# A change to a kernel

A Trainium2 kernel in raw Bass. Each change is traced through the code before it is run; then its result is given, and at the end why.

## The inputs

From the reference program:

~~~python
kernel_name = 'mk_adaln_d1_jaxref_r8_43ea11'
~~~

The reference program's inputs, by name, type and shape:

~~~text
L0_attn_x: float32 [4, 512, 256]
L0_attn_wq: float32 [256, 256]
L0_attn_wk: float32 [256, 64]
L0_attn_wv: float32 [256, 64]
L0_attn_wo: float32 [256, 256]
L0_ffn_gate_w: float32 [16, 256]
L0_ffn_expert_up_w: float32 [16, 352, 256]
L0_ffn_expert_down_w: float32 [16, 256, 176]
L0_ffn_shared_up_w: float32 [704, 256]
L0_ffn_shared_down_w: float32 [256, 352]
L0_c: float32 [4, 256]
L0_wmod: float32 [256, 1536]
~~~

## The kernel

This version passes the check below. Parts that the changes do not touch are left out, as marked.

~~~python
from contextlib import ExitStack
import numpy as np
import concourse.bass as bass
from concourse import mybir
P = 128
ALU = mybir.AluOpType
ACT = mybir.ActivationFunctionType
AX = mybir.AxisListType
F32 = mybir.dt.float32
I32 = mybir.dt.int32
U32 = mybir.dt.uint32
BF16 = mybir.dt.bfloat16
B, T, D = 4, 512, 256
NH, NKV, HD = 32, 8, 8
REP = NH // NKV
DC = D // P
QT = T // P
NT = B * QT
GH = NKV // 2
HH = NH // 2
E, I = 16, 176
G, TOPG, TOPK = 4, 2, 4
I1 = I - P
SCHUNKS = (P, P, 2 * I - 2 * P)
PARTS = 3
PR = PARTS * PARTS * HD
KR = PR + PARTS
EPS = 1e-5
# ... lines 29 to 36 stand in the diff
SCALE = float(HD) ** -0.5
SA, CA, GA, SB, CB, GB = (DC * n for n in range(6))
HALVES = 2 * B
GROUPS = [(q, kt) for q in range(QT) for kt in (q, *range(q))]
NG = len(GROUPS)
E_TOT = NG * GH
FIRST = {q: GROUPS.index((q, q)) for q in range(QT)}
S_HEADS = {0: 4, 1: 2, 2: 1, 3: 1}
S_PAIRS = {q: HH // (2 * S_HEADS[q]) for q in range(QT)}
S_BASE = {q: sum(S_PAIRS[k] for k in range(q)) for q in range(QT)}
S_TOT = sum(S_PAIRS.values())
WEIGH = {n: (1, n + 8) if n < 2 else (0, n - 2) for n in range(NG)}
LEAVE = {1: (1, 3), 2: (0, 0), 4: (0, 1), 7: (0, 2)}
SLOTS = 4
QBUF = 3
def adaln_block(nc, x, wq, wk, wv, wo, gate_t, up_t, down_t, shared_up_t, shared_down_t, c_t, wmod, out):
    q_parts = nc.dram_tensor("q_parts", (B, 2, PARTS, HD, HH * T), BF16, kind="Internal").ap()
    k_parts = nc.dram_tensor("k_parts", (B, PARTS, 2, HD, GH * T), BF16, kind="Internal").ap()
    mod_rows = nc.dram_tensor("mod_rows", (B, 4 * D), F32, kind="Internal").ap()
# ... lines 56 to 60 left out
    with ExitStack() as ctx:
        def sb(name, shape, dt=F32):
            return ctx.enter_context(nc.sbuf_tensor(name, shape, dt))
        def sem(name):
            return ctx.enter_context(nc.semaphore(name))
        bank = ctx.enter_context(nc.psum_tensor("bank", [P, 8, 512], F32))
        ident = sb("ident", [P, P])
# ... lines 68 to 72 left out
        counts = sb("counts", [P, 3 * E + 2 * TILES + 1])
# ... lines 74 to 83 left out
        def region(start):
            place = [start]
            def take(*dims, dt=F32):
                n = int(np.prod(dims))
                words = n // 2 if dt == BF16 else n
                piece = arena[:, place[0]:place[0] + words]
                place[0] += words
                assert place[0] <= arena.shape[1]
                if dt != F32:
                    piece = piece.bitcast(dt)
                names = "abcd"[:len(dims)]
                return piece.rearrange(f"p ({' '.join(names)}) -> p {' '.join(names)}", **dict(zip(names, dims)))
            return take
        take = region(0)
# ... lines 98 to 101 left out
        take = region(23552)
        ws_up = take(DC, 4 * I)
# ... lines 104 to 106 left out
        V_AT, O_AT = 30369, 34465
        take = region(V_AT)
# ... lines 109 to 119 left out
        take = region(0)
        wmod_sb = take(DC, 6 * D)
        parts = [take(3, PARTS, T, dt=BF16) for i in range(2)]
        take = region(26001)
        hT = [take(DC, T) for i in range(2)]
        res = take(3, T)
        wq_sb = take(DC, D)
        wk_sb = take(DC, NKV * HD)
        wv_sb = take(DC, NKV * HD)
        c_sb = take(DC, B)
        sc_sb = take(DC, B)
        take = region(O_AT)
        xn = take(QT, D)
        row_mod = take(4, D)
        row_abs = take(2, D)
        row_sgn = take(2, D)
        counts_i = take(3 * E + 2 * TILES + 1).bitcast(I32)
        take = region(0)
        y_back = take(B, 2, QT, D)
        take = region(0)
        w_up = take(E, DC, 2 * I)
        w_down = [take(E, D) for c in range(2)]
        h2T = [take(DC, T) for b in range(B)]
        h2T = [h2T[1], h2T[2], h2T[0], h2T[3]]
        take = region(V_AT)
# ... lines 145 to 156 stand in the diff
        norm_mv = sb("norm_mv", [P, NT, 2])
        norm_sd = sb("norm_sd", [P, NT])
        norm_rs = sb("norm_rs", [P, NT])
        rt = sb("rt", [P, 8, QT, E])
        sel_bf = sb("sel_bf", [P, QT, E], BF16)
        taken = sb("taken", [P, E])
        slot_f = sb("slot_f", [P, QT, TOPK])
        minus_half = sb("minus_half", [P, QT])
        slots = sb("slots", [P, NT, TOPK], U32)
        few = sb("few", [P, 8, E])
        big = sb("big", [P, QT, TOPK, E])
        tab = big[0:1].rearrange("p a b c -> p (a b c)")[:, 0:3 * TILES].rearrange("p (a t) -> p a t", a=3)
        totals = sb("totals", [P, 64])[:, :]
        inverse = sb("inverse", [P, 64])[:, :]
        best = sb("best", [P, QT, 8])
        chosen = sb("chosen", [P, QT, 8], U32)
        more = [sb(f"more{i}", [P, QT, G, G], BF16) for i in range(2)]
        pad_row = sb("pad_row", [1, E], I32)
        tile_row = sb("tile_row", [1, TILES], I32)
        tile_expert = sb("tile_expert", [1, TILES], I32)
        names = """norm2 y_mm added norm_st norm_mv centred inverse_sd spread2 rows_turned turned w_in wm_in wg_in c_in wo_in
# ... lines 178 to 180 left out
            lg_done soft exp_l route chain pchain inverted p_ready numbered gate_in ws_up_in wu_in wd_in wd_zero
            ws_in filled sh_up sh_silu sh_a sh_down ys_ready ys_out0 ys_out1 y_zero subtracted sel_ready
            pos_done pos_used routed run_done table rows_out pad_out cleared tx_done xT_ready up_done silu_done
            a_ready ta_done aT_ready dn_done yo_ready extra scat0 scat1 fin out_done""".split()
        s = {n: sem(n) for n in names}
        x_in = [sem(f"x_in{b}") for b in range(B)]
        q_out = [sem(f"q_out{i}") for i in range(2)]
        q_in = [sem(f"q_in{i}") for i in range(QBUF)]
        k_in = [sem(f"k_in{i}") for i in range(QBUF)]
        nm_in = [sem("nm_in_even"), sem("nm_in_odd")]
        y_out = [sem("y_out0"), sem("y_out1")]
        y_in = [sem("y_in0"), sem("y_in1")]
        t_in = [sem("t_in0"), sem("t_in1")]
        i_out = [sem("i_out0"), sem("i_out1")]
# ... lines 195 to 199 left out
        def above(eng, signal, count):
            if count > 0:
                eng.wait_ge(signal, count)
        def layer_norm(dve, b, to):
# ... lines 204 to 213 left out
            above(dve, s["tr_done"], b)
            for i in range(QT):
                last = nc.vector.tensor_scalar(to(i), X[:, b * QT + i, :], ln_mv[:, i, 0:1], ln_rs[:, i:i + 1],
                                               ALU.subtract, ALU.mult)
# ... lines 218 to 251 left out
        def centre(dve, m, i):
            if i == 0:
                dve.wait_ge(s["norm_mv"], m + 1)
            t = m * QT + i
            nc.vector.scalar_tensor_tensor(out=rows[:, t, 0:D], in0=X[:, t, :], scalar=norm_mv[:, t, 0:1],
                                           in1=gate_bc[:, m, 3, :], op0=ALU.subtract,
                                           op1=ALU.mult).then_inc(s["centred"], 1)
        def scale_rows(dve, m, i):
            if i == 0:
                dve.wait_ge(s["inverse_sd"], m + 1)
                dve.wait_ge(s["centred"], QT * m + QT)
            t = m * QT + i
            nc.vector.scalar_tensor_tensor(out=rows[:, t, 0:D], in0=rows[:, t, 0:D], scalar=norm_rs[:, t:t + 1],
                                           in1=gate_bc[:, m, 2, :], op0=ALU.mult, op1=ALU.add).then_inc(s["norm2"], 1)
        PLACE = {}
        at_ = 0
        for name, num in (("first", E), ("k128", E), ("token", NT), ("tile", TILES),
                          ("tile128", TILES), ("partition", 1)):
            PLACE[name] = counts[:, at_:at_ + num]
            at_ += num
        ys_out = [s["ys_out0"], s["ys_out1"]]
        xt_in = [sem(f"xt_in{i}") for i in range(XT)]
        scat = [s["scat0"], s["scat1"]]
        back = [sem(f"y_back{b}") for b in range(B)]
        with nc.Block() as block:
            @block.sync
            def _(sp):
                def load_x(b):
                    sp.dma_start(X[:, b * QT:b * QT + QT, :], x[b].rearrange("(t p) d -> p t d", p=P)).then_inc(x_in[b], 16)
                def store_parts(b):
                    i = b % 2
                    sp.wait_ge(s["low_done"], b + 1)
                    sp.dma_start(q_parts[b].rearrange("h j d (n t) -> (d n) (h j) t", n=HH),
                                 parts[i][:, 0:2, :, :].rearrange("p h j t -> p (h j) t")).then_inc(q_out[i], 16)
                    sp.dma_start(k_parts[b].rearrange("j h d (g t) -> (h d g) j t", g=GH),
                                 parts[i][0:64, 2, :, :]).then_inc(q_out[i], 16)
                def load_half(u):
                    b, h, i = u // 2, u % 2, u % QBUF
                    for n in range(PARTS):
                        rows_ = slice(PARTS * HD * n, PARTS * HD * n + PARTS * HD)
                        sp.dma_start(Q[i][rows_, :, :].rearrange("p n t -> p (n t)"),
                                     q_parts[b, h].rearrange("j d m -> (j d) m")).then_inc(q_in[i], 16)
                        sp.dma_start(K[i][rows_, :, :].rearrange("p g t -> p (g t)"),
# ... lines 295 to 301 left out
                def send_values(u):
                    h = u % 2
                    sp.wait_ge(s["o_free"], QT * u + QT)
                    above(sp, y_in[h], 32 * (u // 2))
# ... lines 306 to 310 left out
                def fetch_values(u):
                    h = u % 2
                    sp.wait_ge(y_out[h], 128 * (u // 2 + 1))
                    above(sp, s["y_ready"], u)
                    if u % 2 == 0:
                        above(sp, s["x2_ready"], u)
# ... lines 317 to 372 left out
                        put_negm(u + 1, 1)
                    if u > 0:
                        spread_inverse(u - 1)
                    if u + 1 < HALVES:
                        put_negm(u + 1, 2)
                    if u == 1:
                        sp.wait_ge(s["filled"], 1)
                        zeros = fill[:, 0:D].unsqueeze(1).to_broadcast([P, NT + 1, D])
                        sp.dma_start(y_sum[1].rearrange("(t p) d -> p t d", p=P), zeros).then_inc(s["y_zero"], 16)
                        sp.dma_start(y_sum[0][NT * P:, :], fill[:, 0:D]).then_inc(s["y_zero"], 16)
                        sp.dma_start(x_rows[DUMMY:, :], fill[:, :]).then_inc(s["pad_out"], 16)
                u = HALVES - 1
                send_values(u)
                sp.wait_ge(y_out[1], 128 * B)
                sp.wait_ge(s["y_ready"], u)
                sp.dma_start(Yp[0][:, :], y_values[1].rearrange("g r d t -> (g r d) t")).then_inc(y_in[1], 16)
                sp.dma_start(Yp[1][:, :], y_totals[1].unsqueeze(1).to_broadcast([GH * REP, HD, T])).then_inc(y_in[1], 16)
                sp.wait_ge(s["av_done"], NG * HALVES)
# ... lines 391 to 398 stand in the diff
                        row = sp.value_load(pad_row[0:1, bass.ds(4 * e4 + i, 1)], min_val=0, max_val=DUMMY - P)
                        sp.dma_start(x_rows[bass.ds(row, P), :], fill[:, :]).then_inc(s["pad_out"], 16)
                sp.wait_ge(s["sh_down"], 2 * B)
                def load(t):
                    row = sp.value_load(tile_row[0:1, t:t + 1], min_val=0, max_val=DUMMY)
                    sp.dma_start(xt[t % XT], x_rows[bass.ds(row, P), :]).then_inc(xt_in[t % XT], 16)
                sp.wait_ge(s["table"], 1)
                sp.wait_ge(s["rows_out"], 16 * NT * TOPK)
                sp.wait_ge(s["pad_out"], 16 * (E + 1))
                for t in range(TILES):
                    if t >= XT:
                        sp.wait_ge(scat[t % 2], 16 * ((t - XT) // 2 + 1))
                    load(t)
                for i in range(2):
                    sp.wait_ge(scat[i], 16 * ((TILES + 1 - i) // 2))
                for b in range(B):
                    for i in range(2):
                        sp.dma_start(y_back[:, b, i], y_sum[i][b * T:b * T + T, :].rearrange("(t p) d -> p t d", p=P)
                                     ).then_inc(back[b], 16)
                for b in range(B):
                    sp.wait_ge(s["fin"], 3 * b + 3)
                    sp.dma_start(out[b].rearrange("(t p) d -> p t d", p=P),
                                 X[:, b * QT:b * QT + QT, :]).then_inc(s["out_done"], 16)
                sp.wait_ge(s["out_done"], 16 * B)
            @block.tensor
            def _(pe):
                def turn_x(b):
                    pe.wait_ge(s["xn_ready"], b + 1)
                    above(pe, s["h_ready"], DC * b)
                    for c in range(DC):
                        for i in range(QT):
                            last = nc.tensor.transpose(bank[:, c, i * P:i * P + P], xn[:, i, c * P:c * P + P], ident[:, :])
                    last.then_inc(s["tr_done"], 1)
                def project_in(b):
# ... lines 433 to 437 left out
                    above(pe, s["res1"], b - 1)
# ... lines 439 to 443 left out
                    above(pe, s["v_done"], b)
                    for i in range(QT):
                        for c in range(DC):
                            last = nc.tensor.matmul(bank[:, 5, i * 64:i * 64 + 64], h_[:, c, i * P:i * P + P],
                                                    wv_sb[:, c, :], start=(c == 0), stop=(c == DC - 1),
                                                    skip_group_check=True)
                    last.then_inc(s["qkv_done"], 1)
                    above(pe, s["res1"], b)
# ... lines 452 to 463 left out
                def scores_for_max(u, q, i):
# ... lines 465 to 471 left out
                    above(pe, s["s_free"], pair - 1)
                    for j in range(2):
                        for c in range(heads):
                            head = (2 * i + j) * heads + c
                            nc.tensor.matmul(bank[:, buf + j, c * n:c * n + n], Q[k][0:PR, head, q * P:q * P + P],
                                             K[k][0:PR, head // REP, 0:n], start=(c == 0), stop=False,
                                             skip_group_check=True)
                        view = bank[:, buf + j, 0:heads * n].rearrange("p (i n) -> p i n", i=heads)
                        last = nc.tensor.matmul(view[:, :, n - P:n], ident_bf[:, :], mask_qk[:, 0:heads, :],
                                                start=False, stop=True, skip_group_check=True)
                    last.then_inc(s["s_ready"], 1)
                def scores(u, n, g):
# ... lines 484 to 488 left out
                    if u < HALVES - 1 or j < 2:
                        above(pe, s["st_free"], tile - 1)
# ... lines 491 to 494 left out
                    nc.tensor.matmul(bank[:, score_bank(u, tile), :], K[k][0:KR, g, kt * P:kt * P + P],
                                     Q[k][0:KR, g * REP:g * REP + REP, q * P:q * P + P], start=True, stop=True,
                                     skip_group_check=True).then_inc(s["st_ready"], 1)
                def weigh_values(u, n):
                    b, h, (q, kt) = u // 2, u % 2, GROUPS[n]
                    pe.wait_ge(s["st_free"], E_TOT * u + GH * n + GH)
                    if kt == q:
                        pe.wait_ge(s["p_ready"], GH * (QT * u + q) + GH)
                        above(pe, s["o_free"], QT * u + q)
                    for g in range(GH):
                        last = nc.tensor.matmul(bank[32 * g:32 * g + 32, OBANK, :], V[:, b * QT + kt, h * GH + g, :],
                                                probs[:, (NG * u + n) % SLOTS, g, :], start=(kt == q),
                                                stop=(kt == max(q - 1, 0)), skip_group_check=True)
                    last.then_inc(s["av_done"], 1)
                def turn_max(u, q):
                    use = misc_use["turn", u, q]
                    pe.wait_ge(s["s_free"], S_TOT * u + S_BASE[q] + S_PAIRS[q])
                    above(pe, s["misc_free"], use)
                    nc.tensor.transpose(bank[0:HH, MISC, 0:P], negm[u % 2][:, q, :], ident[:, :]).then_inc(s["misc_ready"], 1)
                def project(b, w):
                    use = misc_use["project", b, w]
                    pe.wait_ge(s["y_ready"], 2 * b + 2)
                    above(pe, s["misc_free"], use)
                    for i in range(2):
                        t = (2 * w + i) * P
                        for h in range(2):
                            last = nc.tensor.matmul(bank[:, MISC, i * D:i * D + D], Y[h][:, t:t + P], wo_sb[:, h, :],
                                                    start=(h == 0 and i == 0), stop=(h == 1), skip_group_check=True)
# ... lines 523 to 556 left out
                def turn_rows2(m):
# ... lines 558 to 564 left out
                    for c in range(DC):
                        k = 2 + c if m < B - 1 else 7 - c
                        for i in range(QT):
                            last = nc.tensor.transpose(bank[:, k, i * P:i * P + P],
                                                       rows[:, m * QT + i, c * P:c * P + P], ident[:, :])
                    last.then_inc(s["rows_turned"], 1)
                def logits(m):
# ... lines 572 to 576 left out
                    for i in range(QT):
                        for c in range(DC):
                            last = nc.tensor.matmul(bank[:, MISC, i * E:i * E + E], h2T[m][:, c, i * P:i * P + P],
                                                    gate_sb[:, c, :], start=(i == 0 and c == 0), stop=(c == DC - 1),
                                                    skip_group_check=True)
                    last.then_inc(s["misc_ready"] if m < B - 1 else s["lg_done"], 1)
                def positions(m):
# ... lines 584 to 591 left out
                    nc.tensor.matmul(bank[:, k, 0:QT * E], before_bf[:, :], flat, start=True, stop=False,
                                     skip_group_check=True)
                    for i in range(1, QT):
                        nc.tensor.matmul(bank[:, k, i * E:QT * E], ones_bf[:, :], flat[:, 0:(QT - i) * E],
                                         start=False, stop=(i == QT - 1), skip_group_check=True)
                    for i in range(QT):
                        last = nc.tensor.matmul(bank[:, k, QT * E:QT * E + E], ones_bf[:, :],
                                                flat[:, i * E:i * E + E], start=False, stop=(i == QT - 1),
                                                skip_group_check=True)
# ... lines 601 to 603 left out
                for m in range(2 * DC):
                    for c in range(DC):
                        last = nc.tensor.matmul(bank[:, 7, m * B:m * B + B], wmod_sb[:, c, m * P:m * P + P],
                                                sc_sb[:, c, :], start=(c == 0), stop=(c == DC - 1),
                                                skip_group_check=True)
# ... lines 609 to 635 left out
                def shared_up(n, k):
# ... lines 637 to 640 left out
                    for i in range(2):
                        c0 = i * 2 * I + k * P
# ... lines 643 to 646 left out
                def shared_down(n, h):
                    pe.wait_ge(s["sh_a"], 3 * n + 3)
                    above(pe, s["ys_ready"], 2 * n - 1 + h if n else 0)
# ... lines 650 to 656 left out
                    for i in range(2):
                        tok = (2 * h + i) * P
                        for k, w in enumerate(SCHUNKS):
                            last = nc.tensor.matmul(bank[:, 7 - h, i * D:i * D + D], aT[n % 2][0:w, k, tok:tok + P],
                                                    ws_down[0:w, k, :], start=(i == 0 and k == 0), stop=(k == 2),
                                                    skip_group_check=True)
                    last.then_inc(s["sh_down"], 1)
                def project_last(w):
# ... lines 665 to 669 left out
                    for i in range(2):
                        t = (2 * w + i) * P
                        for h in range(2):
                            last = nc.tensor.matmul(bank[:, 7 - w, i * D:i * D + D], Y[h][:, t:t + P], wo_sb[:, h, :],
                                                    start=(h == 0 and i == 0), stop=(h == 1), skip_group_check=True)
# ... lines 675 to 701 left out
                    shared_down(n, 1)
                pe.wait_ge(s["sh_a"], 3 * B)
                pe.wait_ge(s["ys_ready"], 2 * B)
                def turn_rows(t):
                    pe.wait_ge(xt_in[t % XT], 16 * (t // XT) + 16)
                    above(pe, s["xT_ready"], t - 1)
                    for c in range(DC):
                        last = nc.tensor.transpose(bank[:, t % 2, c * P:c * P + P],
                                                   xt[t % XT][:, c * P:c * P + P], ident[:, :])
                    last.then_inc(s["tx_done"], 1)
                def expert_of(t):
                    return pe.value_load(tile_expert[0:1, t:t + 1], min_val=0, max_val=E - 1)
                def up(t, e):
                    w = w_up.rearrange("p e c n -> p (e c n)")
                    pe.wait_ge(s["xT_ready"], t + 1)
                    above(pe, s["a_ready"], t - 1)
                    for c in range(DC):
                        last = nc.tensor.matmul(bank[:, 2 + t % 2, 0:2 * I], xT[t % 2][:, c, :],
# ... lines 720 to 757 stand in the diff
                    act.wait_ge(s["ln_stats"], b + 1)
                    nc.scalar.activation(ln_sd[:, :], ln_mv[:, :, 1], ACT.Sqrt,
                                         bias=eps[:, :]).then_inc(s["ln_sdev"], 1)
                def modulate(b):
                    act.wait_ge(s["tr_done"], b + 1)
                    above(act, s["qkv_done"], 3 * (b - 1))
                    for c in range(DC):
                        nc.scalar.activation(hT[b % 2][:, c, :], bank[:, c, :], ACT.Identity,
                                             bias=mod[:, SA + c, b:b + 1],
                                             scale=mod[:, CA + c, b:b + 1]).then_inc(s["h_ready"], 1)
                act.wait_ge(s["c_in"], 16)
                nc.scalar.activation(sc_sb, c_sb, ACT.Silu).then_inc(s["silu_c"], 1)
                deviation(0)
                act.wait_ge(s["mod_used"], 2)
                modulate(0)
                deviation(1)
                modulate(1)
                deviation(2)
                for b in range(B):
# ... lines 777 to 781 left out
                    nc.scalar.activation(mine[:, 0:2, 0, :], bank[:, q0:q0 + 2, :], ACT.Copy).then_inc(s["qkv_high"], 1)
# ... lines 783 to 785 left out
                    nc.scalar.activation(V[:, b * QT:b * QT + QT, :, 0:HD],
                                         bank[:, 5, 0:QT * 64].rearrange("p (t g d) -> p t g d", t=QT, g=NKV),
                                         ACT.Copy).then_inc(s["v_done"], 1)
                    act.wait_ge(s["qkv_done"], 3 * b + 3)
                    nc.scalar.activation(mine[0:64, 2, 0, :], bank[0:64, 4, :], ACT.Copy).then_inc(s["qkv_high"], 1)
# ... lines 791 to 793 left out
                    nc.scalar.activation(mine[:, 0:2, 1, :], res[:, 0:2, :], ACT.Copy).then_inc(s["mid_done"], 1)
                    nc.scalar.activation(mine[0:64, 2, 1, :], res[0:64, 2, :], ACT.Copy).then_inc(s["mid_done"], 1)
                    if b == 0:
                        deviation(3)
                def out_of_psum(u, q):
# ... lines 799 to 801 left out
                    if q == 0:
                        above(act, y_out[h], 128 * (u // 2))
# ... lines 804 to 806 left out
                    nc.scalar.activation(O[h][:, :, q * P:q * P + P],
                                         bank[:, OBANK, :].rearrange("p (r t) -> p r t", r=REP),
                                         ACT.Copy).then_inc(s["o_free"], 1)
# ... lines 810 to 812 left out
                def half(u):
                    for n, (q, kt) in enumerate(GROUPS):
                        group = NG * u + n
                        above(act, s["av_done"], group - SLOTS + 1)
# ... lines 817 to 833 left out
                def last_turned():
                    act.wait_ge(s["rows_turned"], B)
                    for c in range(DC):
                        last = nc.scalar.activation(h2T[B - 1][:, c, :], bank[:, 7 - c, :], ACT.Copy)
# ... lines 838 to 842 left out
                def shared_silu(n, k):
# ... lines 844 to 847 left out
                    nc.scalar.activation(sg[k][0:SCHUNKS[k]], bank[0:SCHUNKS[k], 2 * k, :],
                                         ACT.Silu).then_inc(s["sh_silu"], 1)
                def store(n):
                    for h in range(2):
                        act.wait_ge(s["sh_down"], 2 * n + h + 1)
                        if n > 0:
                            act.wait_ge(ys_out[h], 16 * n)
                        nc.scalar.activation(y_shared[:, h], bank[:, 7 - h, :].rearrange("p (t d) -> p t d", t=2),
                                             ACT.Copy).then_inc(s["ys_ready"], 1)
# ... lines 857 to 864 left out
                shared_silu(1, 1)
                last_deviation()
                shared_silu(1, 2)
                last_turned()
                shared_silu(2, 0)
                exponential(B - 1)
                store(0)
                shared_silu(2, 1)
                shared_silu(2, 2)
                store(1)
                for k in range(3):
                    shared_silu(3, k)
                for n in range(2, B):
                    store(n)
                def rows_out_of_psum(t):
                    act.wait_ge(s["tx_done"], t + 1)
                    above(act, s["up_done"], t - 1)
                    nc.scalar.activation(xT[t % 2].rearrange("p c n -> p (c n)"), bank[:, t % 2, 0:DC * P],
# ... lines 883 to 906 stand in the diff
                def step(ins):
                    n[0] += 1
                    ins.then_inc(s["pchain"], 1)
                    gp.wait_ge(s["pchain"], n[0])
                def low(b):
                    mid, low_ = parts[b % 2][:, :, 1, :], parts[b % 2][:, :, 2, :]
                    gp.wait_ge(s["mid_done"], 2 * b + 2)
                    nc.gpsimd.tensor_tensor(low_[:, 0:2], res[:, 0:2, :], mid[:, 0:2], ALU.subtract)
                    nc.gpsimd.tensor_tensor(low_[0:64, 2], res[0:64, 2, :], mid[0:64, 2],
                                            ALU.subtract).then_inc(s["low_done"], 1)
                def mask(u, n, g):
                    block_ = probs[:, (NG * u + n) % SLOTS, g, :].rearrange("p (r t) -> p r t", r=REP)
                    gp.wait_ge(s["st_free"], E_TOT * u + GH * n + g + 1)
                    nc.gpsimd.affine_select(out=block_, in_=block_, compare_op=ALU.is_ge, fill=0.0, base=0,
                                            pattern=[[0, REP], [1, P]], channel_multiplier=-1).then_inc(s["p_ready"], 1)
                def split(u, q):
                    k = QT * u + q
                    row, to = nm_rows[q % 2], nm_parts[q % 2]
                    gp.wait_ge(s["misc_free"], misc_use["turn", u, q] + 1)
                    above(gp, nm_in[q % 2], 48 * (k // 2))
# ... lines 927 to 942 left out
                step(nc.gpsimd.memset(ident[:, :], 0.0))
                nc.gpsimd.affine_select(out=ident[:, :], in_=ident[:, :], compare_op=ALU.not_equal, fill=1.0,
# ... lines 945 to 953 left out
                step(nc.gpsimd.tensor_copy(ident_bf[:, :], ident[:, :]))
# ... lines 955 to 969 left out
                for step_, num, cm in ((REGION, E, 0), (P, E, 0), (P, NT, 1), (1, TILES, 0),
                                       (P, TILES, 0), (0, 1, 1)):
# ... lines 972 to 976 left out
                for u in range(HALVES):
# ... lines 978 to 988 left out
                    if u == 0:
# ... lines 990 to 992 left out
                        nc.gpsimd.tensor_scalar(fill[:, D:D + 1].bitcast(U32), PLACE["partition"], float(B * T), None,
                                                ALU.add).then_inc(s["filled"], 1)
                        nc.gpsimd.tensor_copy(rows[:, :, D].bitcast(U32), PLACE["token"]).then_inc(s["numbered"], 1)
                        nc.gpsimd.tensor_copy(taken[:, :], PLACE["first"]).then_inc(s["numbered"], 1)
                gp.wait_ge(s["numbered"], 3)
                for m in range(B):
                    gp.wait_ge(s["routed"], m + 1)
                    for i in range(QT):
                        for k in range(TOPK):
                            t = m * QT + i
                            gp.indirect_dma_start(x_rows, bass.IndirectOffsetOnAxis(ap=slots[:, t, k:k + 1], axis=0),
                                                  rows[:, t, :], None).then_inc(s["rows_out"], 16)
                def add_rows(t):
                    gp.wait_ge(s["yo_ready"], t + 1)
                    above(gp, scat[t % 2], 16 * (t // 2))
                    gp.indirect_dma_start(y_sum[t % 2],
                                          bass.IndirectOffsetOnAxis(ap=xt[t % XT][:, D:D + 1].bitcast(U32), axis=0),
                                          yo[t % YO], None, compute_op=ALU.add).then_inc(scat[t % 2], 16)
# ... lines 1011 to 1013 left out
                for t in range(TILES):
                    add_rows(t)
            @block.vector
            def _(dve):
# ... lines 1018 to 1020 left out
                def residue(b):
                    q0 = 2 if b % 2 == 0 else 6
                    dve.wait_ge(s["qkv_high"], 2 * b + 2)
                    above(dve, s["low_done"], b)
# ... lines 1025 to 1028 left out
                def gate_rows():
                    dve.wait_ge(s["gate_mm"], 1)
                    gates = (bank[0:B, 6, 0:D], bank[0:B, 7, D:2 * D])
                    for k, g_ps in enumerate(gates):
                        nc.vector.tensor_scalar(row_sgn[0:B, k, :], g_ps, 0.0, 2.0, ALU.is_ge, ALU.mult)
                        last = nc.vector.tensor_scalar(row_abs[0:B, k, :], g_ps, -1.0, 0.25, ALU.mult, ALU.max)
# ... lines 1035 to 1039 left out
                    nc.vector.scalar_tensor_tensor(out=row_mod[0:B, 0:2, :], in0=row_sgn[0:B], scalar=-1.0,
                                                   in1=row_abs[0:B], op0=ALU.add,
                                                   op1=ALU.mult).then_inc(s["gate_rows"], 1)
# ... lines 1043 to 1050 left out
                def take_max(u, q):
                    k = QT * u + q
                    dve.wait_ge(s["misc_ready"], misc_use["turn", u, q] + 1)
                    above(dve, s["nm_split"], 4 * (k - 1))
# ... lines 1055 to 1058 left out
                def normalise(u):
                    dve.wait_ge(y_in[u % 2], 32 * (u // 2 + 1))
                    nc.vector.tensor_tensor(Y[u % 2][:, :], Yp[0][:, :], Yp[1][:, :], ALU.mult).then_inc(s["y_ready"], 1)
                def residual(b, w):
# ... lines 1063 to 1066 left out
                    above(dve, s["x2_ready"], 2 * b + w)
                    g1 = gate_bc[:, b, 0, :].unsqueeze(1).to_broadcast([P, 2, D])
                    x_ = X[:, b * QT + 2 * w:b * QT + 2 * w + 2, :]
                    nc.vector.tensor_tensor(prod[:, :, :], bank[:, MISC, :].rearrange("p (i d) -> p i d", i=2), g1,
                                            ALU.mult).then_inc(s["misc_free"], 1)
# ... lines 1072 to 1116 left out
                def before(v, k, to):
# ... lines 1118 to 1123 left out
                    step(nc.vector.tensor_tensor(equal, equal, tri, ALU.mult))
# ... lines 1125 to 1132 left out
                def choose(m):
# ... lines 1134 to 1136 left out
                    step(nc.vector.tensor_tensor(score, expd, over(inv, E), ALU.mult))
# ... lines 1138 to 1141 left out
                    step(nc.vector.tensor_tensor(msk.rearrange("p t (g e) -> p t g e", g=G), by_group,
                                                 tmp[:, :, 0:G].unsqueeze(3).to_broadcast([P, QT, G, E // G]),
                                                 ALU.mult))
# ... lines 1145 to 1153 left out
                    above(dve, s["misc_ready"], misc_use["positions", m - 1] + 1 if m else 0)
# ... lines 1155 to 1158 left out
                    step(nc.vector.tensor_tensor(w, msk, sel, ALU.mult))
                    step(nc.vector.tensor_tensor(rows[:, m * QT:m * QT + QT, D + 1:ROW], w, over(inv, E), ALU.mult))
                def place(m):
# ... lines 1162 to 1171 left out
                    step(nc.vector.tensor_tensor(big[:, :, :, :], big[:, :, :, :], pos.unsqueeze(2).to_broadcast(wide),
                                                 ALU.mult))
                    step(nc.vector.tensor_reduce(slot_f[:, :, :], big[:, :, :, :], AX.X, ALU.add))
                    nc.vector.tensor_copy(slots[:, m * QT:m * QT + QT, :], slot_f[:, :, :]).then_inc(s["routed"], 1)
                def last_residual(w):
# ... lines 1177 to 1179 left out
                    nc.vector.tensor_tensor(prod[:, :, :], bank[:, 7 - w, :].rearrange("p (i d) -> p i d", i=2), g1,
                                            ALU.mult).then_inc(s["added"], 1)
# ... lines 1182 to 1185 left out
                def shared_gated(n, k):
                    w = SCHUNKS[k]
                    dve.wait_ge(s["sh_silu"], 3 * n + k + 1)
                    if n >= 2:
                        dve.wait_ge(s["sh_down"], 2 * n - 2)
                    nc.vector.tensor_tensor(aT[n % 2][0:w, k, :], bank[0:w, 2 * k + 1, :], sg[k][0:w],
                                            ALU.mult).then_inc(s["sh_a"], 1)
                def tables():
                    n, tiles, start, end = (few[:, i, :] for i in range(4, 8))
                    step(nc.vector.tensor_tensor(n, taken[:, :], PLACE["first"], ALU.subtract))
# ... lines 1196 to 1200 left out
                    step(nc.vector.tensor_tensor(ee, earlier[:, :, :], tiles.unsqueeze(1).to_broadcast(square),
                                                 ALU.mult))
                    step(nc.vector.tensor_reduce(start, ee, AX.X, ALU.add))
                    step(nc.vector.tensor_tensor(end, start, tiles, ALU.add))
                    wide = [1, TILES, E]
                    past, weighed = (c[0:1, 0:TILES, :] for c in cmp)
                    step(nc.vector.tensor_tensor(past, PLACE["tile"][0:1].unsqueeze(2).to_broadcast(wide),
                                                 end[0:1].unsqueeze(1).to_broadcast(wide), ALU.is_ge))
                    step(nc.vector.tensor_tensor(weighed, past, tiles[0:1].unsqueeze(1).to_broadcast(wide), ALU.mult))
                    step(nc.vector.tensor_reduce(tab[:, 0, :], past, AX.X, ALU.add))
                    step(nc.vector.tensor_reduce(tab[:, 1, :], weighed, AX.X, ALU.add))
                    step(nc.vector.scalar_tensor_tensor(out=tab[:, 2, :], in0=tab[:, 1, :], scalar=-float(P),
                                                        in1=PLACE["tile128"][0:1], op0=ALU.mult, op1=ALU.add))
                    step(nc.vector.scalar_tensor_tensor(out=tab[:, 1, :], in0=tab[:, 0, :], scalar=float(REGION),
                                                        in1=tab[:, 2, :], op0=ALU.mult, op1=ALU.add))
                    step(nc.vector.tensor_scalar(tile_row[:, :], tab[:, 1, :], float(DUMMY), None, ALU.min))
                    nc.vector.tensor_scalar(tile_expert[:, :], tab[:, 0, :], float(E - 1), None,
# ... lines 1218 to 1276 left out
                    norm_stats(dve, B - 1, i)
                norm_mean(dve, B - 1)
                for i in range(QT):
                    centre(dve, B - 1, i)
                shared_gated(1, 0)
                dve.wait_ge(s["spread2"], B)
                nc.vector.reciprocal(norm_rs[:, (B - 1) * QT:], norm_sd[:, (B - 1) * QT:]).then_inc(s["inverse_sd"], 1)
                for i in range(QT):
                    scale_rows(dve, B - 1, i)
                shared_gated(1, 1)
                shared_gated(1, 2)
                begin(B - 1)
                choose(B - 1)
                place(B - 1)
                for k in range(3):
                    shared_gated(2, k)
                tables()
                for k in range(3):
# ... lines 1295 to 1302 stand in the diff
                    dve.wait_ge(s["dn_done"], t + 1)
                    above(dve, scat[t % 2], 16 * ((t - YO) // 2 + 1))
# ... lines 1305 to 1316 stand in the diff
                    dve.wait_ge(back[b], 32)
                    nc.vector.tensor_tensor(y_back[:, b, 0], y_back[:, b, 0], y_back[:, b, 1],
                                            ALU.add).then_inc(s["fin"], 1)
                    dve.wait_ge(s["fin"], 3 * b + 1)
                    nc.vector.tensor_tensor(y_back[:, b, 0], y_back[:, b, 0], g2, ALU.mult).then_inc(s["fin"], 1)
                    dve.wait_ge(s["fin"], 3 * b + 2)
                    nc.vector.tensor_tensor(x_b, x_b, y_back[:, b, 0], ALU.add).then_inc(s["fin"], 1)
def kernel(L0_attn_x, L0_attn_wq, L0_attn_wk, L0_attn_wv, L0_attn_wo, L0_ffn_gate_w, L0_ffn_expert_up_w,
           L0_ffn_expert_down_w, L0_ffn_shared_up_w, L0_ffn_shared_down_w, L0_c, L0_wmod):
    import numpy as np
    import concourse.bacc as bacc
    from concourse.bass_utils import run_bass_kernel_spmd
    def cols(w, *dims, order):
        a = np.asarray(w)
        n = a.shape[0]
        return a.reshape(n, *dims).transpose(0, *(1 + i for i in order)).reshape(n, -1)
    a = np.asarray
    wq = cols(L0_attn_wq, 2, HH, HD, order=(0, 2, 1))
    wk = cols(L0_attn_wk, 2, GH, HD, order=(0, 2, 1))
    arrays = {
        "x": a(L0_attn_x), "wq": wq, "wk": wk, "wv": a(L0_attn_wv), "wo": a(L0_attn_wo),
        "gate_t": a(L0_ffn_gate_w).T, "up_t": a(L0_ffn_expert_up_w).transpose(0, 2, 1),
        "down_t": a(L0_ffn_expert_down_w).transpose(0, 2, 1), "shared_up_t": a(L0_ffn_shared_up_w).T,
# ... lines 1340 to 1348 left out
~~~

## The check

Each version is built for the chip and then run in the instruction-level simulator with its race detector on. The run must end, and the outputs must be finite and agree with the reference within bounds. A version can fail by a data race, a semaphore race, a deadlock, NaN or inf, wrong values, a read of memory that it has not written, or a refusal by the build. The simulator fills memory that was never written with NaN and refuses most reads of bytes that still belong to an earlier tile.

## Change 1, to the kernel above

~~~diff
--- before.py
+++ after.py
@@ -29,8 +29,8 @@
 NEG = -1e30
 REGION = B * T + P
 TILES = B * T * TOPK // P + E - 1
-XT, YO = 8, 4
-I2 = I // 2
+XT, YO = 12, 4
+PAIRS = (TILES + 1) // 2
 ROW = D + 1 + E
 DUMMY = E * REGION
 ARENA = 40609
@@ -145,12 +145,14 @@
         cmp = [take(TILES + 1, E, dt=BF16) for i in range(2)]
         sg = [take(T) for k in range(3)]
         y_shared = take(2, 2, D)
+        take = region(V_AT + (TILES + 1) * E)
+        act_r = [take(2, P // 2) for i in range(2)]
+        actT = [take(3, P) for i in range(2)]
         aT = [region(O_AT + i * REP * T)(3, T) for i in range(2)]
         tail = region(O_AT)
         xt = [tail(ROW) for i in range(XT)]
         xT = [tail(DC, P) for i in range(2)]
-        act_g = [tail(I) for i in range(2)]
-        actT = [tail(2, P) for i in range(2)]
+        act_g = [tail(I) for i in range(4)]
         yo = [tail(D) for i in range(YO)]
         gate_sb = sb("gate_sb", [P, DC, E])
         norm_st = sb("norm_st", [P, NT, 6])
@@ -391,8 +393,10 @@
                 for c in range(DC):
                     sp.dma_start(w_up[:, :, c, :],
                                  up_t[:, c * P:c * P + P, :].rearrange("e p n -> p e n")).then_inc(s["wu_in"], 16)
-                sp.dma_start(w_down[0][0:I2], down_t[:, 0:I2, :].rearrange("e p n -> p e n")).then_inc(s["wd_in"], 16)
-                sp.dma_start(w_down[1][0:I2], down_t[:, I2:I, :].rearrange("e p n -> p e n")).then_inc(s["wd_in"], 16)
+                sp.dma_start(w_down[0], down_t[:, 0:P, :].rearrange("e p n -> p e n")).then_inc(s["wd_in"], 16)
+                for i in range(2):
+                    sp.dma_start(w_down[1][i * P // 2:i * P // 2 + I1],
+                                 down_t[:, P:I, :].rearrange("e p n -> p e n")).then_inc(s["wd_in"], 16)
                 sp.wait_ge(s["run_done"], 1)
                 with sp.Fori(0, E // 4) as e4:
                     for i in range(4):
@@ -720,38 +724,44 @@
                                                 w[:, bass.ds(e * (DC * 2 * I) + c * 2 * I, 2 * I)],
                                                 start=(c == 0), stop=(c == DC - 1))
                     last.then_inc(s["up_done"], 1)
-                def turn_act(t):
-                    pe.wait_ge(s["a_ready"], t + 1)
-                    above(pe, s["aT_ready"], t - 1)
-                    for c in range(2):
-                        last = nc.tensor.transpose(bank[0:I2, 4 + t % 2, c * P:c * P + P],
-                                                   act_g[t % 2][:, c * I2:c * I2 + I2], ident[:, :])
-                    last.then_inc(s["ta_done"], 1)
-                def down(t, e):
-                    pe.wait_ge(s["aT_ready"], t + 1)
-                    above(pe, s["yo_ready"], t - 1)
-                    for c in range(2):
-                        w = w_down[c].rearrange("p e n -> p (e n)")
-                        last = nc.tensor.matmul(bank[:, 6 + t % 2, 0:D], actT[t % 2][0:I2, c, :],
-                                                w[0:I2, bass.ds(e * D, D)], start=(c == 0), stop=(c == 1))
-                    last.then_inc(s["dn_done"], 1)
+                def turn_act(p):
+                    both = 2 * p + 1 < TILES
+                    pe.wait_ge(s["a_ready"], 2 * p + 1 + both)
+                    above(pe, s["aT_ready"], p - 1)
+                    for i in range(1 + both):
+                        nc.tensor.transpose(bank[:, 4 + p % 2, i * P:i * P + P], act_g[(2 * p + i) % 4][:, 0:P], ident[:, :])
+                    nc.tensor.transpose(bank[:, 4 + p % 2, 2 * P:3 * P], act_r[p % 2].rearrange("p i n -> p (i n)"),
+                                        ident[:, :]).then_inc(s["ta_done"], 1)
+                def down(p):
+                    both = range(2 if 2 * p + 1 < TILES else 1)
+                    main, rest = (w.rearrange("p e n -> p (e n)") for w in w_down)
+                    pe.wait_ge(s["aT_ready"], p + 1)
+                    above(pe, s["yo_ready"], 2 * p)
+                    for i in both:
+                        nc.tensor.matmul(bank[:, 6 + i, 0:D], actT[p % 2][:, i, :],
+                                         main[:, bass.ds(expert[2 * p + i] * D, D)], start=True, stop=False,
+                                         skip_group_check=True)
+                    for i in both:
+                        r = i * P // 2
+                        nc.tensor.matmul(bank[:, 6 + i, 0:D], actT[p % 2][r:r + I1, 2, :],
+                                         rest[r:r + I1, bass.ds(expert.pop(2 * p + i) * D, D)], start=False, stop=True,
+                                         skip_group_check=True).then_inc(s["dn_done"], 1)
                 pe.wait_ge(s["table"], 1)
                 pe.wait_ge(s["wu_in"], 32)
-                pe.wait_ge(s["wd_in"], 32)
-                for t in range(3):
-                    turn_rows(t)
-                expert = {0: expert_of(0)}
-                up(0, expert[0])
-                for t in range(TILES + 1):
-                    if t + 1 < TILES:
-                        expert[t + 1] = expert_of(t + 1)
-                        up(t + 1, expert[t + 1])
-                    if t + 3 < TILES:
-                        turn_rows(t + 3)
-                    if t < TILES:
-                        turn_act(t)
-                    if t > 0:
-                        down(t - 1, expert.pop(t - 1))
+                pe.wait_ge(s["wd_in"], 48)
+                expert = {}
+                turn_rows(0)
+                turn_rows(1)
+                for p in range(-1, PAIRS + 1):
+                    for t in range(2 * p + 2, min(2 * p + 4, TILES)):
+                        expert[t] = expert_of(t)
+                        up(t, expert[t])
+                    for t in range(2 * p + 4, min(2 * p + 6, TILES)):
+                        turn_rows(t)
+                    if 0 <= p < PAIRS:
+                        turn_act(p)
+                    if p > 0:
+                        down(p - 1)
             @block.scalar
             def _(act):
                 def deviation(b):
@@ -883,24 +893,27 @@
                                          ACT.Copy).then_inc(s["xT_ready"], 1)
                 def silu(t):
                     act.wait_ge(s["up_done"], t + 1)
-                    above(act, s["ta_done"], t - 1)
-                    nc.scalar.activation(act_g[t % 2], bank[:, 2 + t % 2, 0:I], ACT.Silu).then_inc(s["silu_done"], 1)
-                def act_out_of_psum(t):
-                    act.wait_ge(s["ta_done"], t + 1)
-                    above(act, s["dn_done"], t - 1)
-                    nc.scalar.activation(actT[t % 2][0:I2].rearrange("p c n -> p (c n)"), bank[0:I2, 4 + t % 2, 0:2 * P],
+                    above(act, s["ta_done"], t // 2 - 1)
+                    nc.scalar.activation(act_g[t % 4], bank[:, 2 + t % 2, 0:I], ACT.Silu).then_inc(s["silu_done"], 1)
+                def act_out_of_psum(p):
+                    act.wait_ge(s["ta_done"], p + 1)
+                    above(act, s["dn_done"], 2 * p - 2)
+                    first = 0 if 2 * p + 1 < TILES else 1
+                    if first:
+                        nc.scalar.activation(actT[p % 2][:, 2, :], bank[:, 4 + p % 2, 2 * P:3 * P], ACT.Copy)
+                    n = 1 if first else 3
+                    nc.scalar.activation(actT[p % 2][:, 0:n, :].rearrange("p c n -> p (c n)"), bank[:, 4 + p % 2, 0:n * P],
                                          ACT.Copy).then_inc(s["aT_ready"], 1)
                 act.wait_ge(s["sh_down"], 2 * B)
                 rows_out_of_psum(0)
                 rows_out_of_psum(1)
-                silu(0)
-                rows_out_of_psum(2)
-                for t in range(TILES):
-                    if t + 1 < TILES:
-                        silu(t + 1)
-                    if t + 3 < TILES:
-                        rows_out_of_psum(t + 3)
-                    act_out_of_psum(t)
+                for p in range(-1, PAIRS):
+                    for t in range(2 * p + 2, min(2 * p + 4, TILES)):
+                        silu(t)
+                    for t in range(2 * p + 4, min(2 * p + 6, TILES)):
+                        rows_out_of_psum(t)
+                    if p >= 0:
+                        act_out_of_psum(p)
             @block.gpsimd
             def _(gp):
                 n = [0]
@@ -1295,8 +1308,10 @@
                     shared_gated(3, k)
                 dve.wait_ge(s["sh_down"], 2 * B)
                 def gated(t):
+                    rest = act_r[t // 2 % 2][:, t % 2, 0:I1]
                     dve.wait_ge(s["silu_done"], t + 1)
-                    nc.vector.tensor_tensor(act_g[t % 2], bank[:, 2 + t % 2, I:2 * I], act_g[t % 2],
+                    nc.vector.tensor_tensor(act_g[t % 4][:, 0:P], bank[:, 2 + t % 2, I:I + P], act_g[t % 4][:, 0:P], ALU.mult)
+                    nc.vector.tensor_tensor(rest, bank[:, 2 + t % 2, I + P:2 * I], act_g[t % 4][:, P:I],
                                             ALU.mult).then_inc(s["a_ready"], 1)
                 def weigh(t):
                     e = dve.value_load(tile_expert[0:1, t:t + 1], min_val=0, max_val=E - 1)
@@ -1305,12 +1320,16 @@
                     nc.vector.tensor_scalar(yo[t % YO], bank[:, 6 + t % 2, 0:D], xt[t % XT][:, bass.ds(e + D + 1, 1)],
                                             None, ALU.mult).then_inc(s["yo_ready"], 1)
                 dve.wait_ge(s["table"], 1)
-                gated(0)
-                for t in range(TILES + 1):
-                    if t + 1 < TILES:
-                        gated(t + 1)
-                    if t > 0:
-                        weigh(t - 1)
+                dve.wait_ge(s["sh_down"], 2 * B)
+                for i in range(2):
+                    nc.vector.memset(act_r[i], 0.0).then_inc(s["extra"], 1)
+                dve.wait_ge(s["extra"], 2)
+                for p in range(-1, PAIRS + 1):
+                    for t in range(2 * p + 2, min(2 * p + 4, TILES)):
+                        gated(t)
+                    if p > 0:
+                        for t in range(2 * p - 2, min(2 * p, TILES)):
+                            weigh(t)
                 for b in range(B):
                     x_b = X[:, b * QT:b * QT + QT, :]
                     g2 = gate_bc[:, b, 1, :].unsqueeze(1).to_broadcast([P, QT, D])
~~~

### Trace

1. The diff, in order.
   - Constants: `XT` 8 to 12, `I2` dropped, `PAIRS` added.
   - Arena: `act_r` and `actT` placed at `V_AT + (TILES + 1) * E`; `act_g` goes from 2 to 4 slots; `xt` has 12.
   - Sync: `w_down` is split 128 + 48 rows, the 48 loaded twice; `wd_in` reaches 48.
   - Tensor: `turn_act(p)` and `down(p)` work on pairs, banks 4 to 7; new loop.
   - Scalar: `silu` waits and slots, `act_out_of_psum(p)`, new loop.
   - Vector: `gated` splits its product; memsets of `act_r` use `extra`; new loop.

2. Constants. `TILES` = 4·512·4/128 + 15 = 79 and `PAIRS` = 40. Pair 39 holds only tile 78. `I1` = 48 and `ROW` = 273.

3. Does the tail fit? From 34465: xt 12·273 = 3276 words to 37741, xT 512 to 38253, act_g 704 to 38957, yo 1024 to 39981. The limit is 40609 words, so 628 words (2512 bytes) remain. The other region starts at 30369 + 1280 = 31649: act_r 256 to 31905, actT 768 to 32673. `cmp` is two pieces of 640 words and ends exactly at 31649, so of `cmp`, `sg` and `y_shared` only `sg` (31649 to 33185) is overlaid, not `y_shared` (33185 to 34209).

4. Is `sg` still in use when overlaid? DVE reads it last in `shared_gated(3, 2)`. The memsets follow `dve.wait_ge(s["sh_down"], 2 * B)`, and the shared down matmuls waited on `sh_a`. ACT writes `actT` only after `ta_done`, which follows `a_ready`. The overlay is ordered.

5. Are xt slots 8 to 11 and the longer tail clear of `aT`? `aT[1]` spans 36513 to 38049. SP loads only after `sh_down` 2B, and ACT's writes follow the same wait. Attention buffers there were consumed before `sh_down` reaches 2B; their exact lines are omitted, and the old tail overlaid much of them as well.

6. Weights. `w_down[0]` receives rows 0..127 on all partitions. `w_down[1]` receives rows 128..175 on partitions 0..47 and on 64..111. PE waits `wd_in` for 48, the complete total of three DMAs. Partitions 88..127 of this range are newly written, but `av_done` at `NG * HALVES` precedes the loads, as it does for the 128-partition `w_up`. Partitions 48..63 and 112..127 of `w_down[1]` stay unwritten; the matmuls read `r:r + I1` with r = 0 or 64, so never those.

7. Does the transposed remainder land opposite its weights? `act_r` flattened puts t%2 = 0 in columns 0..47 and t%2 = 1 in 64..111. The transpose turns these into partitions 0..47 and 64..111 of plane 2, matching `r`. Columns 48..63 and 112..127 hold the memset zeros, so the transpose reads no NaN.

8. Memset order: `extra` rises twice, DVE waits 2, then gates. PE sees the zeros through `a_ready`. No printed line elsewhere uses `extra`; omitted lines could, but nothing shows it.

9. PE array and PSUM. For a full pair the order is main to bank 6, main to bank 7, rest to bank 6 (rows 0..47), rest to bank 7 (rows 64..111). The Trainium skill's PSUM page warns of different row tiles writing one bank together. The two rest matmuls may overlap but use different banks; main and rest on one bank share rows. Could `start=True` on bank 7 clear bank 6? The same page gives the zero region as one bank, so both sums survive until their rest matmul adds. Starts at 0 and 64 are legal row positions.

10. Slot reuse of `act_g`. `silu(4)` waits `ta_done` 4//2 − 1 = 1, so pair 0 is transposed and slot 0 is free; `silu(6)` waits 2. DVE's read of columns 128..175 precedes `a_ready`, which that transpose waited for. `act_r[0]` rewritten by `gated(4)` follows `silu_done` 5, hence `ta_done` 1.

11. `actT` and banks 4/5. `act_out_of_psum(2)` waits `dn_done` 2, which is `down(0)` complete. `turn_act(2)` waits `aT_ready` 1, so bank 4 has been read. Banks 6/7: `down(1)` waits `yo_ready` 2. Banks 2/3: `up(t)` waits `a_ready` t − 1, so both silu and gating of t − 2 are past. xT and banks 0/1 keep their two-tile waits.

12. First trips, for a cycle. PE: turns 0, 1; ups 0, 1; turns 2, 3; ups 2, 3; turns 4, 5; `turn_act(0)` with `a_ready` 2. ACT: rows 0, 1; silu 0, 1; rows 2, 3; silu 2, 3; rows 4, 5; out(0). DVE: gated 0, 1, then 2, 3. At p = 1 PE does ups 4, 5 (`a_ready` 3, 4, already given), turns 6, 7, `turn_act(1)`, `down(0)`; DVE gates 4, 5 before `weigh(0)`, so nobody waits on a later act of its waiter.

13. Middle trip p = 4: PE turns 12 and 13. SP's `load(12)` waits `scat[0]` 16, from tile 0, weighed at DVE p = 1. XT is even, so tile and predecessor share a parity. `weigh(4)` waits scat 16 for yo reuse, also satisfiable.

14. Last trips. p = 38: up(78), silu(78), gated(78). p = 39: `turn_act` waits `a_ready` 79 and transposes one main plane and act_r[1]; its second half is finite data of tile 75, never multiplied. ACT takes the `first` branch: plane 2, then plane 0, never the unwritten columns of a new pair. Its wait is `dn_done` 76, from `down(37)` at PE p = 38. p = 40: `down(39)` waits `yo_ready` 78, and DVE weighs tile 78 after `dn_done` 79. The final scat waits are 40 and 39 additions, as issued.

15. Is one increment enough for two instructions in `gated` and in the last copy? The skill's TensorE page states ACT and DVE queues are strict FIFO, and the increment is on the later one. The second gated product reads columns disjoint from what the first writes, so no same-engine read-after-write arises there.

16. PE holds at most six expert values (tiles 2p−2 to 2p+3), popped in `down`. Four semaphores are added for xt; the printed names stay below the 256 on the core, of which some are reserved. Neither points to a refusal, though the totals are not fully printed.

17. Weighing: no fault survives. The riskiest new access is the plane-2 transpose of `act_r`, closed by the two memsets with `extra` 2 and by `a_ready`; next is the 48-row matmul at partition 64, closed by matching starts and separate banks. The residual risk is hidden use of `extra` or `I2`. The forecast is a clean run.

Verdict before the run: it passes the check (chance of passing: 82 in 100).

### Result

The version was refused by the build.

~~~text
AssertionError: matmul with a register-addressed operand needs every operand at partition 0; lhsT starts at partition 64
  line 1365, in kernel: adaln_block(nc, *args, out)
  line 427, in adaln_block: @block.tensor
  line 764, in _: down(p - 1)
  line 746, in down: nc.tensor.matmul(bank[:, 6 + i, 0:D], actT[p % 2][r:r + I1, 2, :],
~~~

## Trying a fix

The message refuses a matmul in `down` whose `lhsT` starts at partition 64. In `down`, `r = i * P // 2` is 0, then 64. The second remainder matmul takes `actT[p % 2][r:r + I1, 2, :]` and `rest[r:r + I1, bass.ds(...)]`; `bass.ds` with the expert value makes the address a register's, so every operand must start at partition 0. The change's `r` slices set this off. A repair can keep one packed transpose while both operands start at 0. Full-height operands do so if the other tile's half of `lhsT` is zero and all 128 weight rows are finite. Rows 48..63 and 112..127 of `w_down[1]` are never loaded, so each copy must hold 64 rows, with remainders in columns 16..63. Separate remainder transposes would give up the packing. The printed main and `up` matmuls already start at 0.

~~~diff
--- before.py
+++ after.py
@@ -148,5 +148,5 @@
         take = region(V_AT + (TILES + 1) * E)
         act_r = [take(2, P // 2) for i in range(2)]
-        actT = [take(3, P) for i in range(2)]
+        actT = [take(4, P) for i in range(2)]
         aT = [region(O_AT + i * REP * T)(3, T) for i in range(2)]
         tail = region(O_AT)
@@ -396,6 +396,6 @@
                 sp.dma_start(w_down[0], down_t[:, 0:P, :].rearrange("e p n -> p e n")).then_inc(s["wd_in"], 16)
                 for i in range(2):
-                    sp.dma_start(w_down[1][i * P // 2:i * P // 2 + I1],
-                                 down_t[:, P:I, :].rearrange("e p n -> p e n")).then_inc(s["wd_in"], 16)
+                    sp.dma_start(w_down[1][i * P // 2:i * P // 2 + P // 2],
+                                 down_t[:, I - P // 2:I, :].rearrange("e p n -> p e n")).then_inc(s["wd_in"], 16)
                 sp.wait_ge(s["run_done"], 1)
                 with sp.Fori(0, E // 4) as e4:
@@ -743,7 +743,6 @@
                                          skip_group_check=True)
                     for i in both:
-                        r = i * P // 2
-                        nc.tensor.matmul(bank[:, 6 + i, 0:D], actT[p % 2][r:r + I1, 2, :],
-                                         rest[r:r + I1, bass.ds(expert.pop(2 * p + i) * D, D)], start=False, stop=True,
+                        nc.tensor.matmul(bank[:, 6 + i, 0:D], actT[p % 2][:, 2 + i, :],
+                                         rest[:, bass.ds(expert.pop(2 * p + i) * D, D)], start=False, stop=True,
                                          skip_group_check=True).then_inc(s["dn_done"], 1)
                 pe.wait_ge(s["table"], 1)
@@ -899,8 +898,9 @@
                     act.wait_ge(s["ta_done"], p + 1)
                     above(act, s["dn_done"], 2 * p - 2)
-                    first = 0 if 2 * p + 1 < TILES else 1
-                    if first:
-                        nc.scalar.activation(actT[p % 2][:, 2, :], bank[:, 4 + p % 2, 2 * P:3 * P], ACT.Copy)
-                    n = 1 if first else 3
+                    n = 2 if 2 * p + 1 < TILES else 1
+                    for i in range(n):
+                        r = i * P // 2
+                        nc.scalar.activation(actT[p % 2][r:r + P // 2, 2 + i, :],
+                                             bank[r:r + P // 2, 4 + p % 2, 2 * P:3 * P], ACT.Copy)
                     nc.scalar.activation(actT[p % 2][:, 0:n, :].rearrange("p c n -> p (c n)"), bank[:, 4 + p % 2, 0:n * P],
                                          ACT.Copy).then_inc(s["aT_ready"], 1)
@@ -1309,5 +1309,5 @@
                 dve.wait_ge(s["sh_down"], 2 * B)
                 def gated(t):
-                    rest = act_r[t // 2 % 2][:, t % 2, 0:I1]
+                    rest = act_r[t // 2 % 2][:, t % 2, P // 2 - I1:P // 2]
                     dve.wait_ge(s["silu_done"], t + 1)
                     nc.vector.tensor_tensor(act_g[t % 4][:, 0:P], bank[:, 2 + t % 2, I:I + P], act_g[t % 4][:, 0:P], ALU.mult)
@@ -1324,5 +1324,6 @@
                 for i in range(2):
                     nc.vector.memset(act_r[i], 0.0).then_inc(s["extra"], 1)
-                dve.wait_ge(s["extra"], 2)
+                    nc.vector.memset(actT[i][:, 2:4, :], 0.0).then_inc(s["extra"], 1)
+                dve.wait_ge(s["extra"], 4)
                 for p in range(-1, PAIRS + 1):
                     for t in range(2 * p + 2, min(2 * p + 4, TILES)):
~~~

Both register-addressed operands in `down` now start at partition 0. The zero half of plane 2 or 3 cancels the other tile, and columns 0..15 of each half cancel weight rows 112..127. The fourth plane ends `actT` at 32929, below 33185, inside dead `sg`. Memsets reach ACT through `extra` 4, `a_ready` and `ta_done`; `wd_in` stays 48. Hidden uses of `extra` or later values and races remain the risk, but a clean run is likelier. Chance of passing: 82 in 100.

The patched version passed the check.

The pass confirms that full-height remainder operands starting at partition 0 satisfy the build and give right values; the version was not run on a chip. It cures the fault. It gives up the 48-row remainder products and the single evacuation copy per full pair, which now takes three. "each copy must hold 64 rows" is too strong: zero-filling the gaps would serve, as would a fixed-address weight slot at 64. No other printed matmul needs mending.

## Why change 1 failed

The deciding rule comes from the message: a matmul with one register-addressed operand needs all its operands at partition 0, including those with fixed addresses. The `expert` value comes from `pe.value_load`, so the weight operand falls under it from `down(0)`, the first full pair, on. Before the change, `down` read `actT[t % 2][0:I2, c, :]` and `w[0:I2, bass.ds(e * D, D)]`, both starting at partition 0, which protected these lines.

On a chip. The build refuses this version, so no program exists and nothing reaches a chip.

The trace in hindsight. Step 9 went wrong: "Starts at 0 and 64 are legal row positions." That agrees with the starts of 0/32/64/96 on the Trainium skill's TensorE page, but it was applied without asking how the operand is addressed. Step 7 found that `r` covers both starts, and step 16 discussed the `expert` values. The two facts were never joined at `rest[r:r + I1, bass.ds(...)]`. The change was the first printed one to pair `bass.ds` in a matmul with a nonzero start partition, which called for an operand check of its own.

Step 17 again called the matmul at 64 closed "by matching starts and separate banks", which answers row position and bank use but not register addressing.

Steps 7 and 8 hold for the packed transpose and its zeros, on which the patched version still relies.

To carry over. When a change moves a matmul operand to a nonzero start partition, or makes one register-addressed, check where every operand starts and whether any operand of that matmul is addressed through a register such as `bass.ds` of a loaded value. This builder then requires every operand at partition 0, even though 64 is a legal row position otherwise.
